# A change to a kernel

A Trainium2 kernel in raw Bass. Each change is traced through the code before it is run; then its result is given, and at the end why.

## The inputs

From the reference program:

~~~python
kernel_name = 'mk_seq_preln_d1_jaxref_r4_d07f15'
_drawn_inputs = setup_inputs
def setup_inputs(seed: int=0):
    np.random.seed(seed)
    _w = jnp.asarray
    def _L0_attn_setup():
        import jax, jax.numpy as jnp
        import numpy as np
        D_MODEL = 256
        NUM_HEADS = 16
        D_HEAD = 64
        N_CTX = 512
        BATCH = 2
        SEQ = 512
        NEG = 10000000000.0
        key = jax.random.key(seed)
        kx, kk, kq, kv, ko = jax.random.split(key, 5)
        s = 1.0 / np.sqrt(D_MODEL)
        x = jax.random.normal(kx, (BATCH, SEQ, D_MODEL), dtype=jnp.float32)
        W_K = jax.random.normal(kk, (NUM_HEADS, D_HEAD, D_MODEL), dtype=jnp.float32) * s
        W_Q = jax.random.normal(kq, (NUM_HEADS, D_HEAD, D_MODEL), dtype=jnp.float32) * s
        W_V = jax.random.normal(kv, (NUM_HEADS, D_HEAD, D_MODEL), dtype=jnp.float32) * s
        W_O = jax.random.normal(ko, (D_MODEL, D_HEAD * NUM_HEADS), dtype=jnp.float32) * s
        return {'x': x, 'W_K': W_K, 'W_Q': W_Q, 'W_V': W_V, 'W_O': W_O}
    _L0_attn_in = _L0_attn_setup()
    def _L0_ffn_setup():
        import jax, jax.numpy as jnp
        import numpy as np
        NUM_EXPERTS = 8
        TOP_K = 2
        D_MODEL = 256
        EXPERT_CAP = 128
        B, S = (4, 512)
        key = jax.random.key(seed)
        ks = jax.random.split(key, 4)
        scale = 1.0 / np.sqrt(D_MODEL)
        x = jax.random.normal(ks[0], (B, S, D_MODEL), dtype=jnp.float32)
        gate_w = jax.random.normal(ks[1], (D_MODEL, NUM_EXPERTS), dtype=jnp.float32) * scale
        w1 = jax.random.normal(ks[2], (NUM_EXPERTS, D_MODEL, EXPERT_CAP), dtype=jnp.float32) * scale
        b1 = jnp.zeros((NUM_EXPERTS, EXPERT_CAP), dtype=jnp.float32)
        w2 = jax.random.normal(ks[3], (NUM_EXPERTS, EXPERT_CAP, D_MODEL), dtype=jnp.float32) * (1.0 / np.sqrt(EXPERT_CAP))
        b2 = jnp.zeros((NUM_EXPERTS, D_MODEL), dtype=jnp.float32)
        return {'x': x, 'gate_w': gate_w, 'w1': w1, 'b1': b1, 'w2': w2, 'b2': b2}
    _L0_ffn_in = _L0_ffn_setup()
    _d = {'L0_attn_x': _L0_attn_in['x'], 'L0_attn_W_K': _L0_attn_in['W_K'], 'L0_attn_W_Q': _L0_attn_in['W_Q'], 'L0_attn_W_V': _L0_attn_in['W_V'], 'L0_attn_W_O': _L0_attn_in['W_O'], 'L0_ffn_gate_w': _L0_ffn_in['gate_w'], 'L0_ffn_w1': _L0_ffn_in['w1'], 'L0_ffn_b1': _L0_ffn_in['b1'], 'L0_ffn_w2': _L0_ffn_in['w2'], 'L0_ffn_b2': _L0_ffn_in['b2']}
    _x0 = _d['L0_attn_x']
    _d['L0_attn_x'] = jax.random.normal(jax.random.fold_in(jax.random.key(seed), 1), (8, 512, 256), dtype=_x0.dtype)
    del _x0
    return _d
def setup_inputs(seed=0):
    import zlib
    import numpy as np
    out = dict(_drawn_inputs(seed))
    spreads = {'L0_ffn_b1': (0.0, 0.1), 'L0_ffn_b2': (0.0, 0.1)}
    factors = {}
    for name, (base, spread) in spreads.items():
        noise = np.random.default_rng([zlib.crc32(name.encode()), seed]).standard_normal(out[name].shape)
        drawn = base * np.exp(spread * noise) if base else spread * noise
        out[name] = jnp.asarray(drawn.astype(out[name].dtype))
    for name, factor in factors.items():
        out[name] = (out[name] * factor).astype(out[name].dtype)
    return out
~~~

## The kernel

This version passes the check below. Parts that the changes do not touch are left out, as marked.

~~~python
from contextlib import ExitStack
import itertools
import concourse.bass as bass
from concourse import mybir
ALU = mybir.AluOpType
ACT = mybir.ActivationFunctionType
AX = mybir.AxisListType
F32 = mybir.dt.float32
F32R = mybir.dt.float32r
I32 = mybir.dt.int32
U32 = mybir.dt.uint32
P = 128
# ... lines 13 to 18 left out
def need(eng, sem, count):
    if count > 0:
        eng.wait_ge(sem, count)
def build_layer(nc, x, wq_t, wk_t, wv_t, wo_t, gate_w, w1, b1_t, w2, b2, out):
    NB, SEQ, D = x.shape
    F = wq_t.shape[1]
    NE, _, CAP = w1.shape
    DH = 64
    NH = F // DH
    NPAIR = NH // 2
    NT = SEQ // P
    NC = D // P
# ... lines 31 to 33 left out
    SW = P * NT * (NT + 1) // 2
    WSZ = NC * F
    NS = NSPARSE
# ... lines 37 to 40 left out
    PT_AT = {0: 0, 1: 512, 3: 896, 2: 1024}
# ... lines 42 to 85 left out
    GB = 2 * P
    REGION = NS * SEQ + GB
# ... lines 88 to 97 stand in the diff
        def bank(name):
            return ctx.enter_context(nc.psum_tensor(name, [P, BANK], F32))
        def sem(name):
            return ctx.enter_context(nc.semaphore(name))
# ... lines 102 to 108 stand in the diff
        s_sb = sb("s_sb", [P, 2, SW])
        pt_sb = sb("pt_sb", [P, 2, 2, SW])
# ... lines 111 to 113 left out
        earlier = sb("earlier", [P, P], F32R)
        ones = sb("ones", [P, 1], F32R)
        bn_parts = sb("bn_parts", [P, NT, 6])
        bn_mv = sb("bn_mv", [P, NT, 2])
# ... lines 118 to 120 left out
        euler = sb("euler", [P, 1])
# ... lines 122 to 129 stand in the diff
        mv_moe = sb("mv_moe", [P, NT, 2])
# ... lines 131 to 134 left out
        before = sb("before", [P, NE, NE])
# ... lines 136 to 141 left out
        tok_w = sb("tok_w", [P, NB, NT])
        counts = sb("counts", [P, 33])
# ... lines 144 to 150 stand in the diff
            return w_part(i, part)[:, a * SEQ:(a + 1) * SEQ]
# ... lines 152 to 158 left out
        w1_both = w_split[:, 4 * WSZ:6 * WSZ].rearrange("p (r n) -> p r n", r=2)
        w2_both = w_split[:, 2 * WSZ:4 * WSZ].rearrange("p (r n) -> p r n", r=2)
# ... lines 161 to 166 stand in the diff
        b2_raw = spare[:, 768:768 + D]
        h_sb = [s_sb[:, r, 0:SEQ] for r in range(2)]
        h_sel = [pt_sb[:, 1, r, 0:SEQ] for r in range(2)]
        xmT = zT[:, :, 0:NC, :]
# ... lines 171 to 182 stand in the diff
                return spare
# ... lines 184 to 193 left out
        up_bank = [kq_bank, pt_bank[0]]
# ... lines 195 to 197 left out
        xgT_bank = sc_bank[0:2]
        hg_bank = [kq_bank[:, 0:GB], sc_bank[2][:, 0:GB]]
# ... lines 200 to 204 left out
        d_small = sem("d_small")
        d_w1, d_w2, d_b2, d_b2lo = sem("d_w1"), sem("d_w2"), sem("d_b2"), sem("d_b2lo")
        d_dup = sem("d_dup")
        d_out = sem("d_out")
# ... lines 209 to 215 left out
        sc_ready, sc_masked = sem("sc_ready"), sem("sc_masked")
        exp_done, inv_done, p_ready = sem("exp_done"), sem("inv_done"), sem("p_ready")
        pt_ready, pt_copied = sem("pt_ready"), sem("pt_copied")
# ... lines 219 to 223 left out
        d_scatter = sem("d_scatter")
        helper_step = sem("helper_step")
        tab_step = sem("tab_step")
        d_pad = sem("d_pad")
        gates_hi, gates_lo, pick_ready = sem("gates_hi"), sem("gates_lo"), sem("pick_ready")
        moe_w_hi, zero_set = sem("moe_w_hi"), sem("zero_set")
        w1_lo, w2_lo, b2_lo = sem("moe_w1_lo"), sem("moe_w2_lo"), sem("moe_b2_lo")
# ... lines 231 to 256 stand in the diff
            if unit[0:2] == ("mxt", NB - 1):
# ... lines 258 to 263 left out
        def x_tiles(b, t, n):
            return x_sb[:, (b * NT + t) * D:(b * NT + t + n) * D]
        block = ctx.enter_context(nc.Block())
        @block.sync
        def _(sp):
# ... lines 269 to 275 left out
            def duplicate(pair):
                sp.wait_ge(kq_lo, 2 * pair + 1)
                need(sp, d_dup, 32 * pair)
                for head, (src, dst) in enumerate(((0, 64), (64, 0))):
                    sp.dma_start(k_dup[dst:dst + 64, pair % 2, head, :, :].bitcast(F32),
                                 k_dup[src:src + 64, pair % 2, head, :, :].bitcast(F32)).then_inc(d_dup, 16)
            duplicate(0)
            sp.wait_ge(w_lo, 2)
            for c in range(2):
# ... lines 285 to 296 stand in the diff
            for a in range(NT):
                sp.dma_start(w1_raw[:, a, :].rearrange("p (e c h) -> p e c h", e=2, c=NC),
                             w1[2 * a:2 * a + 2].rearrange("e (c p) h -> p e c h", p=P)).then_inc(d_w1, 16)
# ... lines 300 to 311 stand in the diff
                sp.dma_start(w2_raw[:, a, :].rearrange("p (e d) -> p e d", e=2),
                             w2[2 * a:2 * a + 2].rearrange("e p d -> p e d")).then_inc(d_w2, 16)
# ... lines 314 to 357 stand in the diff
            pool.memset(minus_half[:, :], -0.5).then_inc(const_set, 1)
# ... lines 359 to 364 left out
            pool.affine_select(out=ident[:, :], in_=ident[:, :], compare_op=ALU.not_equal, fill=1.0,
                               base=0, pattern=[[-1, P]], channel_multiplier=1).then_inc(const_set, 1)
            pool.affine_select(out=mask[:, SEQ - P:SEQ], in_=mask[:, SEQ - P:SEQ], compare_op=ALU.is_ge,
# ... lines 368 to 373 stand in the diff
                pool.wait_ge(pool_step, b + 1)
                pool.tensor_tensor(rstd[:, :], var_eps[:, :], minus_half[:, :], ALU.pow).then_inc(rstd_ready, 1)
            def rsqrt_moe(b):
                pool.wait_ge(ln_moe_step, 2 * b + 2)
                pool.tensor_scalar(var_moe[:, :], mv_moe[:, :, 1], EPS, None, ALU.add).then_inc(moe_pool_step, 1)
# ... lines 379 to 381 left out
            def shift(b):
# ... lines 383 to 397 left out
            def scatter(r, sent):
# ... lines 399 to 405 stand in the diff
                    pool.wait_ge(moe_w_hi, a // 2 + 1)
                    pool.tensor_tensor(w_quarter(2, 1, a), w1_raw[:, a, :],
                                       w_quarter(2, 0, a).bitcast(F32), ALU.subtract).then_inc(w1_lo, 1)
            def w2_low(parts):
                for a in parts:
                    pool.wait_ge(moe_w_hi, a // 2 + 3)
                    pool.tensor_tensor(w_quarter(1, 1, a), w2_raw[:, a, :],
                                       w_quarter(1, 0, a).bitcast(F32), ALU.subtract).then_inc(w2_lo, 1)
# ... lines 414 to 416 left out
            for b in range(NB):
                for h in range(NH):
# ... lines 419 to 422 left out
                    if h == 6 and b == 0:
                        pool.iota(counts[:, 0:32].bitcast(I32), [[1, 32]], base=0, channel_multiplier=0)\
# ... lines 425 to 430 stand in the diff
                        rsqrt_moe(b - 1)
# ... lines 432 to 434 left out
                        w2_low(W2_LO_IN[h])
# ... lines 436 to 482 stand in the diff
                act.wait_ge(landed, count)
                act.activation(dst, src, ACT.Copy).then_inc(done, 1)
            def attention_weight_hi(i, count=16):
                weight_hi(w_raw[i], w_part(i, 0).rearrange("p (c f) -> p c f", c=2), d_w[i], count, w_hi)
            def xnt_hi(unit, bank=aux_bank):
                act.wait_ge(aux_ready, aux_at[unit] + 1)
                act.activation(unit_parts(unit)[:, 0, unit[2], :], bank[:, :], ACT.Copy).then_inc(xn_hi, 1)
            def take_unit(unit, bank=aux_bank):
                kind, b, n = unit
# ... lines 492 to 527 left out
            def z_part(pair):
                act.wait_ge(z_ready, pair + 1)
                need(act, aux_ready, z_used(pair % NPAIR, pair // NPAIR))
                act.activation(zT[:, 0, pair % HALF, :], z_bank[:, :], ACT.Copy).then_inc(z_hi, 1)
            def gate_exp(r):
                act.wait_ge(route_step, routed(r, HEAD))
# ... lines 534 to 540 stand in the diff
# ... lines 541 to 560 left out
            for b in range(NB):
                for h in range(NH):
# ... lines 563 to 591 left out
                    if head == 0:
                        for t in range(NT):
# ... lines 594 to 608 stand in the diff
                act.activation(hg_parts[j % 2][0], hg[j % 2], ACT.Copy).then_inc(hg_hi, 1)
            def use_gelu():
                act.activation(var_eps[:, 0:1], b1_sb[:, 0:1], ACT.Gelu)
            last_head, last_pair = NH * NB - 1, NPAIR * NB - 1
# ... lines 613 to 622 stand in the diff
                act.wait_ge(selT_made, m + 1)
                for t in range(NT):
                    act.activation(selT[m][32 * t:32 * t + 32, t * P:(t + 1) * P],
                                   selT_bank[32 * t:32 * t + 32, 0:P], ACT.Copy).then_inc(selT_ready, 1)
            def normalise_moe(t):
# ... lines 628 to 640 stand in the diff
                    selT_copy(0)
                if j in NORM_IN:
# ... lines 643 to 647 left out
            for m in range(ND):
                for e in range(NE):
# ... lines 650 to 656 stand in the diff
                    act.activation(h_hi[e % 2], h_sel[e % 2], ACT.Copy).then_inc(h_hi_ready, 1)
# ... lines 658 to 660 left out
        def _(dve):
# ... lines 662 to 689 left out
            def normalise(b):
# ... lines 691 to 697 stand in the diff
# ... lines 698 to 700 left out
# ... lines 701 to 707 stand in the diff
                parts, u = unit_parts(unit), unit[2]
                dve.wait_ge(xn_hi, split_at[unit] + 1)
                dve.tensor_tensor(parts[:, 1, u, :], bank[:, :], parts[:, 0, u, :].bitcast(F32),
                                  ALU.subtract).then_inc(aux_free, 1)
# ... lines 712 to 759 left out
                def link(ins):
                    step[0] += 1
                    ins.then_inc(route_step, 1)
                    dve.wait_ge(route_step, step[0])
# ... lines 764 to 795 left out
            def select(r, part=None):
# ... lines 797 to 812 left out
                else:
                    need(dve, selT_made, r - NS)
                    link(dve.tensor_scalar(sel_pad[:, :, 0:2 * NE].rearrange("p t (r e) -> p t r e", r=2),
                                           rank.unsqueeze(2).broadcast_to([P, NT, 2, NE]), 1.5, None, ALU.is_lt))
            def token_weights(r):
# ... lines 818 to 823 stand in the diff
                dve.wait_ge(aux_ready, n + 1)
                dve.tensor_tensor(logit[:, :, :], place_part[:, 0:NT, :], base[:, :].unsqueeze(1).broadcast_to(tile_bc),
                                  ALU.add).then_inc(route_step, 1)
                dve.wait_ge(route_step, routed(r, SELECT) + 1)
                dve.tensor_tensor(base[:, :], base[:, :], place_part[:, NT, :], ALU.add).then_inc(aux_free, 1)
            def slots(r):
                link = linker(r, SLOTS, 1)
                at = logit[:, :, :]
                dve.wait_ge(aux_free, aux_at["places", r, 0] + 1)
                link(dve.tensor_tensor(at, at, sel[:, :, :].bitcast(F32), ALU.mult))
# ... lines 834 to 840 stand in the diff
                dve.tensor_scalar(earlier[:, :], mask[:, SEQ - P:SEQ], 0.0, None, ALU.is_lt).then_inc(helper_step, 1)
                dve.tensor_scalar(ones[:, :], mask[:, 0:1], 0.0, None, ALU.is_equal).then_inc(helper_step, 1)
                dve.wait_ge(helper_step, 3)
# ... lines 844 to 850 stand in the diff
                    dve.wait_ge(tab_step, done[0])
                def room(at, *shape):
                    size = 1
                    for n in shape:
                        size *= n
                    space = spare[:, at:at + size]
                    return space if len(shape) == 1 else space.rearrange("p (a b) -> p a b", b=shape[1])
                expert, block_no, channel = counts[:, 0:NE], counts[:, 0:NBLK], counts[:, 32:33]
                most = NS * SEQ // GB
                number, limit, blocks, first, end = (room(32 * i, n) for i, n in
# ... lines 861 to 870 stand in the diff
                    link(dve.tensor_scalar(limit, counts[:, 0:most], float(GB), None, ALU.mult))
                    link(dve.tensor_tensor(over, number.unsqueeze(2).broadcast_to([P, NE, most]),
# ... lines 873 to 888 left out
                if part == 3:
                    link(dve.tensor_scalar(owner, owner, float(NE - 1), None, ALU.min))
                    link(dve.tensor_copy(tab_exp, owner))
                    link(dve.tensor_copy(tab_end, base[:, :]))
                    link(dve.tensor_scalar(hot[:, 0:1], channel, float(NE), None, ALU.subtract))
# ... lines 894 to 911 stand in the diff
# ... lines 912 to 922 left out
            for b in range(NB):
                for h in range(NH):
# ... lines 925 to 967 left out
                    if b == 0 and h == 8:
                        weight_lo(gate_raw[:, :, :], gates_w[:, :, 0, :], gates_w[:, :, 1, :], gates_hi, 1, gates_lo)
                    if b == NB - 1 and h in TABLES_IN:
# ... lines 971 to 992 stand in the diff
# ... lines 993 to 1007 left out
                if j == LOGITS_BESIDE + 2:
# ... lines 1009 to 1015 stand in the diff
                for t in range(NT):
# ... lines 1017 to 1033 stand in the diff
                    last = dve.scalar_tensor_tensor(
                        x_tiles(NS + m, t, 1), y_bank[t // 2][:, (t % 2) * D:(t % 2) * D + D],
                        tok_w[:, NS + m, t:t + 1], x_tiles(NS + m, t, 1), ALU.mult, ALU.add)
                    if t % 2 == 1:
                        last.then_inc(res_ready, 1)
            for m in range(ND):
                for e in range(NE):
# ... lines 1041 to 1060 left out
                        select(NS + 1)
# ... lines 1062 to 1068 stand in the diff
                terms = [(s[i], v[j]) for s, v in pairs for i, j in ((0, 0), (0, 1), (1, 0))]
                for n, (s, v) in enumerate(terms):
                    last = pe.matmul(out_ap, s, v, start=(n == 0), stop=(n == len(terms) - 1))
                return last
# ... lines 1073 to 1181 left out
            for b in range(NB):
                for h in range(NH):
# ... lines 1184 to 1226 left out
                        k_or_q(pair + 1, wq, 1)
# ... lines 1228 to 1248 stand in the diff
                need(pe, yg_ready, j - 1)
                for s in range(2):
                    y = yg_bank[j % 2][:, s * D:(s + 1) * D]
                    pe.matmul(y, block_hot[:, j:j + 1].broadcast_to([P, P]), b2s[0], start=True, stop=False)
                    parts = [hg_parts[j % 2][r][:, s * P:(s + 1) * P] for r in range(2)]
# ... lines 1254 to 1314 left out
            def down(n):
                m, e = n // NE, n % NE
                pe.wait_ge(h_lo_ready, n + 1)
                for t in range(NT):
# ... lines 1319 to 1324 left out
                    for i, j in ((0, 0), (0, 1), (1, 0)):
                        last = pe.matmul(y, h[i], w2s[j][:, e, :], start=False,
# ... lines 1327 to 1332 stand in the diff
# ... lines 1333 to 1368 left out
~~~

## The check

Each version is built for the chip and then run in the instruction-level simulator with its race detector on. The run must end, and the outputs must be finite and agree with the reference within bounds. A version can fail by a data race, a semaphore race, a deadlock, NaN or inf, wrong values, a read of memory that it has not written, or a refusal by the build. The simulator fills memory that was never written with NaN and refuses most reads of bytes that still belong to an earlier tile. The race detector takes semaphore waits and drains, with what follows from them, as order. Queue order serves between TensorE's matmuls and transposes, except in the row-tile case below; on another engine it does not order a compute instruction's write after an earlier compute instruction's read, whatever the distance. It also counts as data races, when nothing orders them, two engines on one PSUM bank and 32-partition quadrant, reads included; two matmuls from different row tiles of one tiling mode into one bank and quadrant; and two Pool instructions in which different Q7 cores both read or both write the same 16 partitions, the cores being counted from each operand's start partition. A wait on an engine's compute instruction covers its earlier compute instructions. Most reads of SBUF or PSUM bytes last written under another tensor's name are refused, padding included.

## Change 1, to the kernel above

~~~diff
--- before.py
+++ after.py
@@ -88,10 +88,12 @@
     NBLK = 2 * NS * SEQ // GB + NE - 1
     SPARE_ROWS = (NE - 1) * GB
     NROWS = NE * REGION + SPARE_ROWS
-    NXG = NYG = 4
-    TAB, TAB_ALL = 21, 30
-    xs = nc.dram_tensor("grouped_x", [NROWS, D], F32, kind="Internal").ap()
-    ys = nc.dram_tensor("grouped_y", [NBLK * GB, D], F32, kind="Internal").ap()
+    NXG, NYG, NROUTE = 4, 10, 14
+    TAB, TAB_ALL = 21, 24
+    xs = nc.dram_tensor("grouped_x", [NROWS, D + 1], F32, kind="Internal").ap()
+    ys = nc.dram_tensor("token_y", [2 * NS * SEQ + (2 * NE - 1) * GB, D], F32, kind="Internal").ap()
+    def weight_slot(e):
+        return 4 * e - (15 if e >= 4 else 0)
     with ExitStack() as ctx:
         def sb(name, shape, dt=F32):
             return ctx.enter_context(nc.sbuf_tensor(name, shape, dt))
@@ -102,7 +104,7 @@
         x_sb = sb("x_sb", [P, NB * NT * D])
         w_split = sb("w_split", [P, 4 * 2 * WSZ], F32R)
         xnT = sb("xnT", [P, 2, 2, NC, SEQ], F32R)
-        xn = sb("xn", [P, NT, D])
+        xn = sb("xn", [P, NT, D + 1])
         k_dup = sb("k_dup", [P, 2, 2, 2, SEQ], F32R)
         q_stk = sb("q_stk", [P, 2, 2, SEQ], F32R)
         v_sb = sb("v_sb", [P, NT, F])
@@ -122,8 +124,8 @@
         neg_max = sb("neg_max", [P, 2, NT])
         row_sum = sb("row_sum", [P, 2, NT])
         row_inv = sb("row_inv", [P, 2, NT])
-        b1_sb = sb("b1_sb", [P, NE])
-        b1_now = sb("b1_now", [P, 2])
+        b1_sb = sb("b1_sb", [P, weight_slot(NE - 1) + 1])
+        route = sb("route", [P, NROUTE, 2], U32)
         gate_raw = sb("gate_raw", [P, NC, NE])
         gates_w = sb("gates_w", [P, NC, 2, NE], F32R)
         pick = sb("pick", [P, NE], F32R)
@@ -144,7 +146,7 @@
         base = sb("base", [P, NE])
         place = sb("place", [P, 2, NT])
         tab_int = sb("tab_int", [P, 2 * NBLK + NE], I32)
-        index = sb("index", [P, NS, NT, 2], U32)
+        index = sb("index", [P, NT, 2], U32)
         def w_part(i, part):
             return w_split[:, (2 * i + part) * WSZ:(2 * i + part + 1) * WSZ]
         def w_quarter(i, part, a):
@@ -161,6 +163,9 @@
         b2s = [w_part(0, 0)[:, r * D:(r + 1) * D] for r in range(2)]
         selT = [w_part(0, 0)[:, 2 * D + r * SEQ:2 * D + (r + 1) * SEQ] for r in range(2)]
         block_hot = earlier[:, 0:NBLK]
+        free_route = tok_w[:, :, :].rearrange("p b t -> p (b t)")[:, 0:2 * (NE - 1)]
+        pad_route = gate_raw[:, :, :].rearrange("p c e -> p (c e)")
+        tab_slot = counts[:, 0:NBLK].bitcast(I32)
         tab_row, tab_exp, tab_end = (tab_int[:, i * NBLK:(i + 1) * NBLK if i < 2 else 2 * NBLK + NE] for i in range(3))
         w1_raw = w2_raw = v_sb[:, :, 0:SEQ]
         spare = xn[:, :, :].rearrange("p t d -> p (t d)")
@@ -171,12 +176,14 @@
         h_hi = [k_dup[:, 0, r, 0, :] for r in range(2)]
         h_lo = [k_dup[:, 0, r, 1, :] for r in range(2)]
         xg = [xnT[:, 1, i // 2, i % 2, :].bitcast(F32) for i in range(NXG)]
-        xgT = [[k_dup[:, 1, i, r, :] for r in range(2)] for i in range(2)]
+        xgT = [s_sb[:, i, SEQ:2 * SEQ] for i in range(2)]
         hg_parts = [[q_stk[:, 1, i, r * GB:(r + 1) * GB] for r in range(2)] for i in range(2)]
-        w1_now = [q_stk[:, 0, i, :] for i in range(2)]
+        w1_now = [s_sb[:, i, 2 * SEQ:2 * SEQ + NC * CAP] for i in range(2)]
         done_pt = pt_sb[:, 0, :, :].rearrange("p a n -> p (a n)")
         hg = [done_pt[:, i * GB:(i + 1) * GB] for i in range(2)]
-        yg = [done_pt[:, 2 * GB + i * 2 * D:2 * GB + (i + 1) * 2 * D] for i in range(NYG)]
+        yg = ([done_pt[:, 2 * GB + i * 2 * D:2 * GB + (i + 1) * 2 * D] for i in range(4)]
+              + [v_sb[:, t, SEQ:2 * SEQ] for t in range(NT)] + [pt_sb[:, 1, r, SEQ:2 * SEQ] for r in range(2)])
+        v_flat = v_sb[:, :, :].rearrange("p t f -> p (t f)")
         got = [v_sb[:, 2 * i:2 * i + 2, :].rearrange("p a n -> p (a n)") for i in range(2)]
         def rank_space(r):
             if r >= NS:
@@ -231,26 +238,27 @@
         d_xg = [sem(f"d_xg{i}") for i in range(NXG)]
         d_yg = [sem(f"d_yg{i}") for i in range(NYG)]
         w1_copied = sem("w1_copied")
-        xgT_ready, xgT_hi, xgT_lo = sem("xgT_ready"), sem("xgT_hi"), sem("xgT_lo")
+        xgT_ready, xgT_copied = sem("xgT_ready"), sem("xgT_copied")
+        d_w1_raw = sem("d_w1_raw")
+        pad_set, route_set = sem("pad_route_set"), sem("route_set")
         hg_up, hg_ready, hg_hi, hg_lo = sem("hg_up"), sem("hg_ready"), sem("hg_hi"), sem("hg_lo")
         yg_down, yg_ready = sem("yg_down"), sem("yg_ready")
         d_got = [sem(f"d_got{i}") for i in range(2)]
-        d_last = [sem(f"d_last{t}") for t in range(NT)]
         got_sum, got_used = sem("got_sum"), sem("got_used")
         up_ready, h_ready, mask_ready = sem("up_ready"), sem("h_ready"), sem("mask_ready")
         h_sel_ready, h_hi_ready, h_lo_ready = sem("h_sel_ready"), sem("h_hi_ready"), sem("h_lo_ready")
         y_ready, res_ready = sem("y_ready"), sem("res_ready")
         selT_made, selT_ready = sem("selT_made"), sem("selT_ready")
         GATES_BESIDE, COMPARE_BESIDE, SELECT_BESIDE, WEIGHTS_BESIDE = 1, 2, (3, 4), 8
-        STATS_BESIDE, RSQRT_IN, NORM_IN, MXT_IN, LOGITS_BESIDE = (5, 6, 7), 8, (11, 12, 13, 14), (17, 19), 22
+        STATS_BESIDE, RSQRT_IN, NORM_IN, MXT_IN, LOGITS_BESIDE = (5, 6, 7), 5, (13, 14, 15, 16), (19, 21), 24
         SELT_IN = 6
         GATES_AT, SELECT_AT, SELT_AT = 0, 1, 3
-        COMBINE_AT = {(0, 4): 0, (0, 7): 1, (1, 2): 2, (1, 5): 3, (1, 7): 4}
-        TABLES_IN = (6, 7, 8, 9, 10, 11)
+        COMBINE_AT = {(0, 5): 0, (0, 7): 1, (1, 1): 2, (1, 3): 3, (1, 5): 4, (1, 6): 5}
+        TABLES_IN = (6, 7, 8, 9, 10)
         W1_HI_IN, W2_HI_IN = {10: 0, 11: 1}, {13: 0, 14: 1}
         W1_LO_IN, W2_LO_IN = {11: (0, 1), 12: (2, 3)}, {13: (0, 1), 14: (2, 3)}
-        SENT = list(itertools.product(range(NT), range(2)))
-        SENT_IN = {3: SENT[0:3], 4: SENT[3:6], 5: SENT[6:8]}
+        SENT = [(t, k) for k in range(2) for t in range(NT)]
+        SENT_IN = {3: SENT[0:4], 4: SENT[4:6], 5: SENT[6:8]}
         def divides_on_pool(b, h):
             return not (b == 0 and h < 2)
         def unit_parts(unit):
@@ -285,12 +293,21 @@
                 sp.dma_start(w_raw[3][:, c, :].rearrange("p (g d) -> p g d", g=NG // 2),
                              wo_t[c * (F // 2):(c + 1) * (F // 2), :].rearrange("(g p) d -> p g d", p=P))\
                   .then_inc(d_w[3], 16)
-            sp.dma_start(b1_sb[:, :], b1_t).then_inc(d_small, 16)
+            for e in (0, 4):
+                first = weight_slot(e)
+                sp.dma_start(b1_sb[:, first:first + 13:4].unsqueeze(2), b1_t[:, e:e + 4].unsqueeze(2),
+                             allow_slow_non_contiguous=True)\
+                  .then_inc(d_small, 16)
             sp.dma_start(gate_raw[:, :, :], gate_w.rearrange("(c p) e -> p c e", p=P)).then_inc(d_small, 16)
             duplicate(1)
             for b in range(2, NB):
                 sp.dma_start(x_tiles(b, 0, NT).rearrange("p (t d) -> p t d", t=NT),
                              x[b].rearrange("(t p) d -> p t d", p=P)).then_inc(d_x, 16)
+            sp.wait_ge(pad_set, 1)
+            for i in range(NE - 1):
+                at = NE * REGION + i * GB
+                sp.dma_start(xs[at:at + GB, D:D + 1].rearrange("(s p) d -> p s d", p=P),
+                             free_route[:, 2 * i:2 * i + 2].unsqueeze(2), allow_slow_non_contiguous=True).then_inc(d_pad, 16)
             for pair in range(2, NPAIR * NB - 2):
                 duplicate(pair)
             sp.wait_ge(z_ready, NPAIR * (NB - 1) + HALF)
@@ -300,12 +317,16 @@
             duplicate(NPAIR * NB - 2)
             zeros = mask[:, 0:D]
             sp.wait_ge(tab_step, TAB)
-            sp.dma_start(xs[NE * REGION:NROWS, :].rearrange("(s p) d -> p s d", p=P),
+            sp.wait_ge(pad_set, 2)
+            sp.dma_start(xs[NE * REGION:NROWS, 0:D].rearrange("(s p) d -> p s d", p=P),
                          zeros.unsqueeze(1).broadcast_to([P, SPARE_ROWS // P, D])).then_inc(d_pad, 16)
             for e in range(NE):
                 end = sp.value_load(tab_end[0:1, e:e + 1], min_val=e * REGION, max_val=e * REGION + NS * SEQ)
-                sp.dma_start(xs[bass.ds(end, GB), :].rearrange("(s p) d -> p s d", p=P),
+                sp.dma_start(xs[bass.ds(end, GB), 0:D].rearrange("(s p) d -> p s d", p=P),
                              zeros.unsqueeze(1).broadcast_to([P, 2, D])).then_inc(d_pad, 16)
+                sp.dma_start(xs[bass.ds(end, GB), D:D + 1].rearrange("(s p) d -> p s d", p=P),
+                             pad_route[:, 2 * e:2 * e + 2].unsqueeze(2), allow_slow_non_contiguous=True)\
+                  .then_inc(d_pad, 16)
             duplicate(NPAIR * NB - 1)
             for a in range(NT):
                 sp.wait_ge(w1_lo, a + 1)
@@ -314,44 +335,61 @@
             def load_block(j):
                 row = sp.value_load(tab_row[0:1, j:j + 1], min_val=0, max_val=NROWS - GB)
                 need(sp, xgT_ready, j - NXG + 1)
-                sp.dma_start(xg[j % NXG], xs[bass.ds(row, GB), :].rearrange("(p s) d -> p (s d)", s=2))\
-                  .then_inc(d_xg[j % NXG], 16)
-            def store_block(j):
-                sp.wait_ge(yg_ready, j + 1)
-                sp.dma_start(ys[j * GB:(j + 1) * GB, :].rearrange("(p s) d -> p (s d)", s=2), yg[j % NYG])\
-                  .then_inc(d_yg[j % NYG], 16)
+                sp.dma_start(xg[j % NXG].rearrange("p (s d) -> p s d", s=2),
+                             xs[bass.ds(row, GB), 0:D].rearrange("(p s) d -> p s d", s=2)).then_inc(d_xg[j % NXG], 16)
+                if j >= NROUTE:
+                    old = j - NROUTE
+                    sp.wait_ge(d_yg[old % NYG], 32 * (old // NYG + 1))
+                sp.dma_start(route[:, j % NROUTE, :].bitcast(F32).unsqueeze(2),
+                             xs[bass.ds(row, GB), D:D + 1].rearrange("(p s) d -> p s d", s=2),
+                             allow_slow_non_contiguous=True).then_inc(d_xg[j % NXG], 16)
+            def load_w1_again(parts):
+                for a in parts:
+                    sp.wait_ge(w2_lo, a + 1)
+                    for i in range(2):
+                        sp.dma_start(w1_raw[:, a, i * NC * CAP:(i + 1) * NC * CAP].rearrange("p (c h) -> p c h", c=NC),
+                                     w1[a + 4 * i].rearrange("(c p) h -> p c h", p=P)).then_inc(d_w1_raw, 16)
             sp.wait_ge(d_scatter, 16 * 2 * NT * NS)
-            sp.wait_ge(d_pad, 16 * (NE + 1))
+            sp.wait_ge(d_pad, 16 * (3 * NE))
             sp.wait_ge(kq_ready, 2 * NPAIR * NB)
             for j in range(NXG):
                 load_block(j)
+            load_w1_again((0, 1))
             sp.wait_ge(zero_set, 1)
             for t in range(NT):
                 sp.dma_start(b2_raw[32 * t:32 * t + NE, :], b2).then_inc(d_b2, 16)
+            load_w1_again((2, 3))
             sp.wait_ge(b2_lo, 1)
             for t in range(NT):
                 sp.dma_start(b2s[0][32 * t + NE:32 * t + 2 * NE, :].bitcast(F32),
                              b2s[1][32 * t:32 * t + NE, :].bitcast(F32)).then_inc(d_b2lo, 16)
-            load_block(NXG)
-            for j in range(NBLK):
-                if j + NXG + 1 < NBLK:
-                    load_block(j + NXG + 1)
-                store_block(j)
+            for j in range(NXG, NBLK):
+                load_block(j)
             def store_result(b):
                 sp.dma_start(out[b].rearrange("(t p) d -> p t d", p=P),
                              x_tiles(b, 0, NT).rearrange("p (t d) -> p t d", t=NT)).then_inc(d_out, 16)
-            for b in range(NS - 1):
-                if b == 3:
+            def load_results(r):
+                need(sp, got_used, r - 1)
+                for k in range(2):
+                    at = (k * NS + r) * SEQ
+                    sp.dma_start(got[r % 2][:, k * NT * D:(k + 1) * NT * D].rearrange("p (t d) -> p t d", t=NT),
+                                 ys[at:at + SEQ, :].rearrange("(t p) d -> p t d", p=P)).then_inc(d_got[r % 2], 16)
+            for i in range(NYG):
+                sp.wait_ge(d_yg[i], 32 * len(range(i, NBLK, NYG)))
+            load_results(0)
+            load_results(1)
+            for r in range(NS):
+                sp.wait_ge(got_used, r + 1)
+                if r + 2 < NS:
+                    load_results(r + 2)
+                store_result(r)
+                if r == 2:
                     sp.wait_ge(res_ready, 2)
                     store_result(NS)
-                sp.wait_ge(got_used, b + 1)
-                store_result(b)
-            sp.wait_ge(res_ready, 4)
-            store_result(NS + 1)
             for u in range(2):
-                sp.wait_ge(got_used, NS + u)
-                sp.dma_start(out[NS - 1][u * 2 * P:(u + 1) * 2 * P, :].rearrange("(t p) d -> p t d", p=P),
-                             x_tiles(NS - 1, 2 * u, 2).rearrange("p (t d) -> p t d", t=2)).then_inc(d_out, 16)
+                sp.wait_ge(res_ready, 3 + u)
+                sp.dma_start(out[NB - 1][u * 2 * P:(u + 1) * 2 * P, :].rearrange("(t p) d -> p t d", p=P),
+                             x_tiles(NB - 1, 2 * u, 2).rearrange("p (t d) -> p t d", t=2)).then_inc(d_out, 16)
             sp.wait_ge(d_out, 16 * (NB + 1))
         @block.gpsimd
         def _(pool):
@@ -368,6 +406,7 @@
                                fill=-NEG, base=0, pattern=[[-1, P]], channel_multiplier=1).then_inc(const_set, 1)
             pool.affine_select(out=before[:, :, :], in_=before[:, :, :], compare_op=ALU.is_ge, fill=0.0,
                                base=-1, pattern=[[1, NE], [-1, NE]], channel_multiplier=0).then_inc(const_set, 1)
+            pool.iota(free_route.bitcast(I32), [[P, 2 * (NE - 1)]], base=2 * NS * SEQ + NE * GB, channel_multiplier=1)                .then_inc(pad_set, 1)
             def rsqrt(b):
                 pool.wait_ge(ln_step, 2 * b + 2)
                 pool.tensor_scalar(var_eps[:, :], bn_mv[:, :, 1], EPS, None, ALU.add).then_inc(pool_step, 1)
@@ -399,7 +438,12 @@
                 if sent[0] == SENT[0]:
                     pool.wait_ge(route_step, routed(r, SLOTS))
                 for t, k in sent:
-                    pool.indirect_dma_start(xs, bass.IndirectOffsetOnAxis(ap=index[:, r, t, k:k + 1], axis=0),
+                    if t == 0:
+                        need(pool, d_scatter, 16 * NT * (2 * r + k))
+                        pool.iota(xn[:, :, D:D + 1].bitcast(I32), [[P, NT], [0, 1]], base=(k * NS + r) * SEQ,
+                                  channel_multiplier=1).then_inc(route_set, 1)
+                        pool.wait_ge(route_set, 2 * r + k + 1)
+                    pool.indirect_dma_start(xs, bass.IndirectOffsetOnAxis(ap=index[:, t, k:k + 1], axis=0),
                                             xn[:, t, :], None).then_inc(d_scatter, 16)
             def w1_low(parts):
                 for a in parts:
@@ -425,6 +469,10 @@
                             .then_inc(const_set, 1)
                         pool.iota(counts[:, 32:33].bitcast(I32), [[0, 1]], base=0, channel_multiplier=1)\
                             .then_inc(const_set, 1)
+                    if h == 10 and b == 0:
+                        pool.wait_ge(gates_lo, 1)
+                        pool.iota(pad_route.bitcast(I32), [[P, 2 * NE]], base=2 * NS * SEQ, channel_multiplier=1)\
+                            .then_inc(pad_set, 1)
                     if h in SENT_IN and 0 <= b - 2 < NS:
                         scatter(b - 2, SENT_IN[h])
                     if h == 9 and b > 0:
@@ -436,47 +484,19 @@
                     if h == 14 and b == NB - 1:
                         pool.wait_ge(aux_ready, aux_at["mxt", NB - 2, 1] + 1)
                         pool.memset(b2_raw, 0.0).then_inc(zero_set, 1)
-            def block_weights(j):
-                e = pool.value_load(tab_exp[0:1, j:j + 1], min_val=0, max_val=NE - 1)
-                if j == 0:
-                    pool.wait_ge(sc_ready, 3 * (NH * NB - 2))
-                    pool.wait_ge(w1_lo, 4)
-                need(pool, hg_up, j - 1)
-                need(pool, hg_ready, j - 1)
-                pool.tensor_copy(b1_now[:, j % 2:j % 2 + 1], b1_sb[:, bass.ds(e, 1)])
-                pool.tensor_copy(w1_now[j % 2].rearrange("p (r n) -> p r n", r=2),
-                                 w1_both[:, :, bass.ds(e * (NC * CAP), NC * CAP)]).then_inc(w1_copied, 1)
-            def hidden_lo(j):
-                pool.wait_ge(hg_hi, j + 1)
-                pool.tensor_tensor(hg_parts[j % 2][1], hg[j % 2], hg_parts[j % 2][0].bitcast(F32), ALU.subtract)\
-                    .then_inc(hg_lo, 1)
+            def block_scatter(j):
+                pool.wait_ge(yg_ready, j + 1)
+                pool.wait_ge(d_xg[j % NXG], 32 * (j // NXG + 1))
+                for i in range(2):
+                    pool.indirect_dma_start(ys, bass.IndirectOffsetOnAxis(ap=route[:, j % NROUTE, i:i + 1], axis=0),
+                                            yg[j % NYG][:, i * D:(i + 1) * D], None).then_inc(d_yg[j % NYG], 16)
             pool.wait_ge(moe_w_hi, 5)
             pool.tensor_tensor(b2s[1], b2_raw, b2s[0].bitcast(F32), ALU.subtract).then_inc(b2_lo, 1)
-            pool.wait_ge(tab_step, TAB)
-            block_weights(0)
-            block_weights(1)
-            hidden_lo(0)
             for j in range(NBLK):
-                if j + 2 < NBLK:
-                    block_weights(j + 2)
-                if j + 1 < NBLK:
-                    hidden_lo(j + 1)
+                block_scatter(j)
                 if j == RSQRT_IN:
                     rsqrt_moe(NB - 1)
                     shift(NB - 1)
-            def gather(r):
-                need(pool, got_used, r - 1)
-                for t in range(NT):
-                    for k in range(2):
-                        at = (k * NT + t) * D
-                        pool.indirect_dma_start(got[r % 2][:, at:at + D], None, ys,
-                                                bass.IndirectOffsetOnAxis(ap=index[:, r, t, k:k + 1], axis=0))\
-                            .then_inc(d_last[t] if r == NS - 1 else d_got[r % 2], 16)
-            pool.wait_ge(tab_step, TAB_ALL)
-            for i in range(NYG):
-                pool.wait_ge(d_yg[i], 16 * len(range(i, NBLK, NYG)))
-            for r in range(NS):
-                gather(r)
         @block.scalar
         def _(act):
             def weight_hi(src, dst, landed, count, done):
@@ -534,7 +554,7 @@
                 act.activation(gate[:, :, :], logit[:, :, :], ACT.Exp).then_inc(route_exp, 1)
             def prepare_experts(b, h):
                 if b == 0 and h == 7:
-                    weight_hi(gate_raw[:, :, :], gates_w[:, :, 0, :], d_small, 32, gates_hi)
+                    weight_hi(gate_raw[:, :, :], gates_w[:, :, 0, :], d_small, 48, gates_hi)
                     for t in range(NT):
                         r = slice(32 * t, 32 * t + 32)
                         last = act.activation(pick[r, :], ident[r, 32 * t:32 * t + NE], ACT.Copy)
@@ -594,15 +614,19 @@
                             take_unit(("v0", 0, t), start_bank[t % 2])
                         attention_weight_hi(3, 32)
                     prepare_experts(b, h)
-            def xg_hi(j):
-                act.wait_ge(xgT_ready, j + 1)
+            slots = []
+            def block_weights(j):
+                slots.append(act.value_load(tab_slot[0:1, j:j + 1], min_val=0, max_val=weight_slot(NE - 1)))
+                if j < 2:
+                    act.wait_ge(pt_ready, 3 * (NH * NB - 1 + j))
+                    act.wait_ge(d_w1_raw, 16 * NE)
                 need(act, hg_up, j - 1)
-                act.activation(xgT[j % 2][0], xgT_bank[j % 2][:, :], ACT.Copy).then_inc(xgT_hi, 1)
+                act.activation(w1_now[j % 2], v_flat[:, bass.ds(slots[j] * (NC * CAP), NC * CAP)], ACT.Copy)\
+                   .then_inc(w1_copied, 1)
             def hidden(j):
                 act.wait_ge(hg_up, j + 1)
-                act.wait_ge(w1_copied, j + 1)
                 need(act, hg_lo, j - 1)
-                act.activation(hg[j % 2], hg_bank[j % 2], ACT.Gelu, bias=b1_now[:, j % 2:j % 2 + 1])\
+                act.activation(hg[j % 2], hg_bank[j % 2], ACT.Gelu, bias=b1_sb[:, bass.ds(slots[j], 1)])\
                    .then_inc(hg_ready, 1)
                 act.wait_ge(hg_ready, j + 1)
                 need(act, yg_down, j - 1)
@@ -613,10 +637,11 @@
             z_part(last_pair - 1)
             pt_copy(last_head, 0)
             pt_copy(last_head, 1)
-            xg_hi(0)
+            act.wait_ge(tab_step, TAB_ALL)
+            block_weights(0)
             pt_copy(last_head, 2)
-            xg_hi(1)
             use_gelu()
+            block_weights(1)
             z_part(last_pair)
             hidden(0)
             def selT_copy(m):
@@ -628,13 +653,13 @@
                 act.wait_ge(shift_ready, 1)
                 act.wait_ge(b2_lo, 1)
                 act.wait_ge(route_step, routed(NS, SELECT))
-                last = act.activation(xn[:, t, :], x_tiles(NB - 1, t, 1), ACT.Identity,
+                last = act.activation(xn[:, t, 0:D], x_tiles(NB - 1, t, 1), ACT.Identity,
                                       bias=shift_moe[:, t:t + 1], scale=rstd_moe[:, t:t + 1])
                 if t == NT - 1:
                     last.then_inc(xm_ready, 1)
             for j in range(NBLK):
                 if j + 2 < NBLK:
-                    xg_hi(j + 2)
+                    block_weights(j + 2)
                 if j + 1 < NBLK:
                     hidden(j + 1)
                 if j == SELT_IN + 1:
@@ -650,7 +675,7 @@
                     n = m * NE + e
                     act.wait_ge(up_ready, n + 1)
                     need(act, h_sel_ready, n - 1)
-                    act.activation(h_sb[e % 2], up_bank[e % 2][:, :], ACT.Gelu, bias=b1_sb[:, e:e + 1])\
+                    act.activation(h_sb[e % 2], up_bank[e % 2][:, :], ACT.Gelu, bias=b1_sb[:, weight_slot(e):weight_slot(e) + 1])\
                        .then_inc(h_ready, 1)
                     act.wait_ge(h_sel_ready, n + 1)
                     need(act, y_ready, n - 1)
@@ -691,7 +716,7 @@
                 dve.wait_ge(rstd_ready, b + 1)
                 need(dve, d_scatter, 16 * 2 * NT * min(max(b - 2, 0), NS))
                 for t in range(NT):
-                    last = dve.tensor_scalar(xn[:, t, :], x_tiles(b, t, 1), bn_mv[:, t, 0:1],
+                    last = dve.tensor_scalar(xn[:, t, 0:D], x_tiles(b, t, 1), bn_mv[:, t, 0:1],
                                              rstd[:, t:t + 1], ALU.subtract, ALU.mult)
                 last.then_inc(xn_ready, 1)
             def normalise_moe(b):
@@ -701,7 +726,7 @@
                 else:
                     dve.wait_ge(d_scatter, 16 * 2 * NT * NS)
                 for t in range(NT):
-                    last = dve.tensor_scalar(xn[:, t, :], x_tiles(b, t, 1), mv_moe[:, t, 0:1],
+                    last = dve.tensor_scalar(xn[:, t, 0:D], x_tiles(b, t, 1), mv_moe[:, t, 0:1],
                                              rstd_moe[:, t:t + 1], ALU.subtract, ALU.mult)
                 last.then_inc(xm_ready, 1)
             def xnt_lo(unit, bank=aux_bank):
@@ -818,6 +843,8 @@
                 link = linker(r, WEIGHTS)
                 chosen = sel[:, :, :].bitcast(F32) if r < NS else sel_pad[:, :, 0:NE]
                 link(dve.tensor_tensor(gate[:, :, :], gate[:, :, :], chosen, ALU.mult))
+                if r == 0:
+                    dve.wait_ge(d_pad, 16 * (NE - 1))
                 link(dve.tensor_reduce(tok_w[:, r, :], gate[:, :, :], AX.X, ALU.add))
             def take_places(r):
                 n = aux_at["places", r, 0]
@@ -834,7 +861,8 @@
                 link(dve.tensor_reduce(place[:, 0, :], at, AX.X, ALU.max))
                 link(dve.tensor_reduce(place[:, 1, :], at, AX.X, ALU.add))
                 link(dve.tensor_tensor(place[:, 1, :], place[:, 1, :], place[:, 0, :], ALU.subtract))
-                link(dve.tensor_copy(index[:, r, :, :].rearrange("p t k -> p k t"), place[:, :, :]))
+                need(dve, d_scatter, 16 * 2 * NT * r)
+                link(dve.tensor_copy(index[:, :, :].rearrange("p t k -> p k t"), place[:, :, :]))
             def constants():
                 dve.wait_ge(const_set, 11)
                 dve.tensor_copy(counts[:, :], counts[:, :].bitcast(I32)).then_inc(helper_step, 1)
@@ -844,7 +872,7 @@
                 dve.tensor_scalar(base[:, :], counts[:, 0:NE], float(REGION), None, ALU.mult).then_inc(helper_step, 1)
                 dve.wait_ge(helper_step, 4)
             def block_tables(part):
-                done = [(0, 5, 10, 15, TAB, 26)[part]]
+                done = [(0, 5, 10, 15, TAB)[part]]
                 def link(ins):
                     done[0] += 1
                     ins.then_inc(tab_step, 1)
@@ -861,10 +889,6 @@
                                                      enumerate((NE, most, NE, NE, NE)))
                 owner, passed, hot = room(160, NBLK), room(224, NBLK), room(288, 2)
                 over, ahead, past = room(320, NE, most), room(448, NE, NE), room(512, NBLK, NE)
-                start, shift, jump = room(32, NE), room(96, NE), room(0, NE - 1)
-                row, move = room(320, NS * NT * 2), room(384, NS * NT * 2)
-                beyond = room(512, NS * NT * 2, NE - 1)
-                where = index[:, :, :, :].rearrange("p b t k -> p (b t k)")
                 if part == 0:
                     dve.wait_ge(d_scatter, 16 * 2 * NT * NS)
                     link(dve.scalar_tensor_tensor(number, expert, -float(REGION), base[:, :], ALU.mult, ALU.add))
@@ -894,18 +918,9 @@
                     link(dve.tensor_scalar(past[:, :, 0], owner, channel, None, ALU.is_equal))
                     link(dve.scalar_tensor_tensor(block_hot, owner, hot[:, 0:1], past[:, :, 0], ALU.is_equal, ALU.add))
                 if part == 4:
-                    link(dve.tensor_scalar(start, expert, float(REGION), None, ALU.mult))
-                    link(dve.scalar_tensor_tensor(shift, first, float(GB), start, ALU.mult, ALU.subtract))
-                    link(dve.tensor_tensor(jump, shift[:, 1:NE], shift[:, 0:NE - 1], ALU.subtract))
-                    link(dve.tensor_copy(row, where))
-                    link(dve.tensor_tensor(beyond, row.unsqueeze(2).broadcast_to([P, NS * NT * 2, NE - 1]),
-                                           start[:, 1:NE].unsqueeze(1).broadcast_to([P, NS * NT * 2, NE - 1]), ALU.is_ge))
-                if part == 5:
-                    link(dve.tensor_tensor(beyond, beyond, jump.unsqueeze(1).broadcast_to([P, NS * NT * 2, NE - 1]),
-                                           ALU.mult))
-                    link(dve.tensor_reduce(move, beyond, AX.X, ALU.add))
-                    link(dve.tensor_tensor(row, row, move, ALU.add))
-                    link(dve.tensor_copy(where, row))
+                    link(dve.tensor_scalar(past[:, :, 1], owner, 3.5, -15.0, ALU.is_gt, ALU.mult))
+                    link(dve.scalar_tensor_tensor(passed, owner, 4.0, past[:, :, 1], ALU.mult, ALU.add))
+                    link(dve.tensor_copy(tab_slot, passed))
             dve.wait_ge(d_x0, 16)
             stats(0)
             normalise(0)
@@ -971,22 +986,31 @@
                         block_tables(TABLES_IN.index(h))
                     if b == NB - 1 and h == 11:
                         normalise_moe(b - 1)
-            def xg_lo(j):
-                dve.wait_ge(xgT_hi, j + 1)
-                dve.tensor_tensor(xgT[j % 2][1], xgT_bank[j % 2][:, :], xgT[j % 2][0].bitcast(F32), ALU.subtract)\
-                   .then_inc(xgT_lo, 1)
+            def xg_copy(j):
+                if j < 2:
+                    dve.wait_ge(pt_ready, 3 * (NH * NB - 1 + j))
+                dve.wait_ge(xgT_ready, j + 1)
+                need(dve, hg_up, j - 1)
+                dve.tensor_copy(xgT[j % 2], xgT_bank[j % 2][:, :]).then_inc(xgT_copied, 1)
+            def hidden_lo(j):
+                dve.wait_ge(hg_hi, j + 1)
+                dve.tensor_tensor(hg_parts[j % 2][1], hg[j % 2], hg_parts[j % 2][0].bitcast(F32), ALU.subtract)\
+                   .then_inc(hg_lo, 1)
             def block_output(j):
                 dve.wait_ge(yg_down, j + 1)
-                need(dve, d_yg[j % NYG], 16 * (j // NYG))
+                need(dve, d_yg[j % NYG], 32 * (j // NYG))
                 dve.tensor_copy(yg[j % NYG], yg_bank[j % 2][:, :]).then_inc(yg_ready, 1)
             last_pair = NPAIR * NB - 1
             z_part(last_pair - 1)
-            xg_lo(0)
-            xg_lo(1)
+            xg_copy(0)
+            xg_copy(1)
             z_part(last_pair)
+            hidden_lo(0)
             for j in range(NBLK):
                 if j + 2 < NBLK:
-                    xg_lo(j + 2)
+                    xg_copy(j + 2)
+                if j + 1 < NBLK:
+                    hidden_lo(j + 1)
                 if j == 0:
                     for u in range(2):
                         add_output(("o1", NB - 1, u), end_bank[u])
@@ -1009,7 +1033,7 @@
                     route_head(NB - 1)
             def combine(r):
                 parts = got[r % 2]
-                dve.wait_ge(d_got[r % 2], 16 * 2 * NT * (r // 2 + 1))
+                dve.wait_ge(d_got[r % 2], 32 * (r // 2 + 1))
                 dve.tensor_tensor(parts[:, 0:NT * D], parts[:, 0:NT * D], parts[:, NT * D:2 * NT * D], ALU.add)\
                    .then_inc(got_sum, 1)
                 dve.wait_ge(got_sum, r + 1)
@@ -1017,17 +1041,6 @@
                     last = dve.scalar_tensor_tensor(x_tiles(r, t, 1), parts[:, t * D:(t + 1) * D], tok_w[:, r, t:t + 1],
                                                     x_tiles(r, t, 1), ALU.mult, ALU.add)
                 last.then_inc(got_used, 1)
-            def combine_last(r):
-                parts = got[r % 2]
-                for t in range(NT):
-                    first, second = (parts[:, (k * NT + t) * D:(k * NT + t + 1) * D] for k in range(2))
-                    dve.wait_ge(d_last[t], 16 * 2)
-                    dve.tensor_tensor(first, first, second, ALU.add).then_inc(got_sum, 1)
-                    dve.wait_ge(got_sum, r + 1 + t)
-                    last = dve.scalar_tensor_tensor(x_tiles(r, t, 1), first, tok_w[:, r, t:t + 1], x_tiles(r, t, 1),
-                                                    ALU.mult, ALU.add)
-                    if t % 2 == 1:
-                        last.then_inc(got_used, 1)
             def result(m, tiles):
                 dve.wait_ge(y_ready, NE * (m + 1))
                 for t in tiles:
@@ -1062,7 +1075,6 @@
                     if (m, e) in COMBINE_AT:
                         combine(COMBINE_AT[m, e])
             result(ND - 1, range(NT))
-            combine_last(NS - 1)
         @block.tensor
         def _(pe):
             def split_product(out_ap, pairs):
@@ -1228,21 +1240,21 @@
                     if h % 2 == 1 and pair + 2 < NPAIR * NB:
                         k_or_q(pair + 2, wk, 0)
             def block_transposes(j):
-                pe.wait_ge(d_xg[j % NXG], 16 * (j // NXG + 1))
-                need(pe, xgT_lo, j - 1)
+                pe.wait_ge(d_xg[j % NXG], 32 * (j // NXG + 1))
+                need(pe, xgT_copied, j - 1)
                 for c in range(NC):
                     for s in range(2):
                         last = pe.transpose(xgT_bank[j % 2][:, c * GB + s * P:c * GB + (s + 1) * P],
                                             xg[j % NXG][:, s * D + c * P:s * D + (c + 1) * P], ident[:, :])
                 last.then_inc(xgT_ready, 1)
             def block_up(j):
-                pe.wait_ge(xgT_lo, j + 1)
+                pe.wait_ge(xgT_copied, j + 1)
                 pe.wait_ge(w1_copied, j + 1)
                 need(pe, hg_ready, j - 1)
-                split_product(hg_bank[j % 2],
-                              [([w1_now[j % 2][:, (r * NC + c) * CAP:(r * NC + c + 1) * CAP] for r in range(2)],
-                                [xgT[j % 2][r][:, c * GB:(c + 1) * GB] for r in range(2)]) for c in range(NC)])\
-                    .then_inc(hg_up, 1)
+                for c in range(NC):
+                    last = pe.matmul(hg_bank[j % 2], w1_now[j % 2][:, c * CAP:(c + 1) * CAP],
+                                     xgT[j % 2][:, c * GB:(c + 1) * GB], start=(c == 0), stop=(c == NC - 1))
+                last.then_inc(hg_up, 1)
             def block_down(j):
                 expert = pe.value_load(tab_exp[0:1, j:j + 1], min_val=0, max_val=NE - 1)
                 pe.wait_ge(hg_lo, j + 1)
@@ -1327,6 +1339,7 @@
                                          stop=(e == NE - 1 and t % 2 == 1 and i == 1))
                 last.then_inc(y_ready, 1)
             pe.wait_ge(hg_ready, NBLK)
+            pe.wait_ge(w1_lo, 4)
             pe.wait_ge(pick_ready, 1)
             pe.wait_ge(z_lo, NPAIR * NB)
             pe.wait_ge(aux_free, aux_at["o1", NB - 1, 1] + 1)
~~~

### Trace

1. Hunks in order.
 - `NYG` 4→10, new `NROUTE=14`, `TAB_ALL` 30→24. `xs` gains column D, `ys` becomes a token-ordered buffer, and `weight_slot` is new.
 - `xn` gains a column. `b1_sb` is widened, `b1_now` dropped, `route` added, and `index` loses its batch axis.
 - New views: `free_route` on `tok_w`, `pad_route` on `gate_raw`, `tab_slot` on `counts`.
 - `xgT` and `w1_now` move to `s_sb`. `yg` also takes `v_sb` and `pt_sb[:,1]`.
 - Semaphores: `xgT_copied`, `d_w1_raw`, `pad_set`, `route_set`. `d_last` is removed.
 - Schedule constants shift.
 - SP: split b1 loads, route padding, route loads, w1 reload, result loads.
 - Pool: iotas and `block_scatter`; `block_weights`, `hidden_lo` and `gather` leave it.
 - ACT: `block_weights` and a bias at a register offset.
 - DVE: `xg_copy`, `hidden_lo`, shorter tables, no `combine_last`.
 - PE: plain fp32 up product and `wait_ge(w1_lo, 4)`.

2. Sizes. With NB=8 and ND=2, NS=6, so NBLK=24+7=31. `ys` has 6144+15·256=9984 rows. `pad_route` covers 6144..8191 (16 columns of 128). `free_route` starts at 6144+2048=8192 and has 14 columns, ending at 9983. The ranges are disjoint and in bounds. SBUF per partition: xn +16, b1_sb +24, b1_now −8, route +112, index −160 bytes, which is a net decrease.

3. `weight_slot` gives 0,4,8,12 for e=0..3 and 1,5,9,13 for e=4..7. `load_w1_again` puts `w1[a+4*i]` at `w1_raw[:, a, i*256:...]`, which is flat offset (4a+i)·256 in `v_flat`. The b1 slices `0:13:4` and `1:14:4` hit the same slots. The table computes 4·owner, minus 15 when owner > 3.5. All three agree.

4. `tok_w` holds `free_route` first. Could `token_weights(0)` overwrite it under the DMA? `dve.wait_ge(d_pad, 16 * (NE - 1))` needs 112, exactly the seven DMAs. Later `d_pad` increments come after `tab_step` reaches 21, which follows this DVE wait. The final count is 7+1+16=24=3·NE. `gate_raw` is reused only after `gates_lo`, and the DVE instruction behind that waited for `gates_hi`. Both old readers are covered.

5. Scatter to `xs`. `SENT` now lists four tiles for k=0, then four for k=1. At t=0 Pool waits `16 * NT * (2 * r + k)`: for r=0, 0 then 64; for r=5, 640 then 704. Every earlier DMA read of column D is finished, and `route_set` orders the iota before the issue. The value (k·6+r)·512+128t+p matches `at` in `load_results`. The single `index` is rewritten only after `16 * 2 * NT * r`. Closed.

6. With the row pitch at 257, `b2_raw` (flat 768..1023) spans the end of xn tile 2 and most of tile 3. Could `normalise_moe(2)` on ACT destroy it? Each tile waits `b2_lo` 1, which follows the Pool read, itself behind the fifth `moe_w_hi`. The earlier memset waits for the last mxt unit of batch 6, which covers all tiles. `room` stays below 760. How `rank_space` users slice `spare` is left out.

7. Tables: part 4 starts at 21 and adds three links, reaching 24. It runs at h=10, before `normalise_moe` at h=11 overwrites `owner`. `tab_slot` is written last, after `expert` and `block_no` have been read. ACT waits for 24 before its first `value_load`. PE's `tab_exp` load used to be covered through Pool's `w1_copied`; that increment is now ACT's, and ACT has waited for the tables.

8. `s_sb` reuse: columns 512..1023 and 1024..1279 fit SW=1280. Slot 0 last holds head 126, slot 1 head 127. Both writers wait for `pt_ready` 381 or 384, three per head, so PE has read the probabilities. In steady state both wait `hg_up` ≥ j−1, the product of block j−2. `h_sb` uses 0..511 and is disjoint.

9. w1 reload: part a waits `w2_lo` ≥ a+1, so Pool has read that raw quarter, and ACT before it through `moe_w_hi`. Eight DMAs give 128=16·NE. Does ACT's wait for 128 close a cycle? SP needs `w2_lo` 4 and `zero_set`, both from Pool by h=14, and issues parts 2 and 3 before it waits for `b2_lo`. No later ACT instruction is needed.

10. Block loads: two DMAs per block, 32 on `d_xg[j%4]`. Could block 4 help satisfy Pool's wait for block 0? `load_block(4)` waits `xgT_ready` 1, and PE had waited for the full 32. The Trainium skill's DMA page warns about two DMAs in flight sharing a semaphore; only the full total of both is used here, so the warning is met. At j=14 SP waits `d_yg[0]` ≥ 32 before reusing route slot 0; at j=30, old=16 and `d_yg[6]` ≥ 64. Blocks 0 and 16 therefore have their offsets consumed.

11. `yg`: ten 512-column buffers; `done_pt` uses 512+4·512=2560 exactly. `v_sb[:, t, 512:1024]` never meets the reloaded w1 in 0..511. DVE passed `z_part(last_pair)` before writing any, so attention reads are done. Block 10 waits `d_yg[0]` ≥ 32. Row 2p+s is kept through load, transpose, down and scatter; real tokens have distinct destinations and padding goes beyond 6143. Spare-row assignment per block is left out.

12. Stall check. Pool stops after block 5 in `rsqrt_moe` until DVE finishes the statistics at j=7. DVE needs no `d_yg` before j=10, so it gets there. On DVE, `hidden_lo(1)` now precedes `add_output` of o1; it needs ACT `hidden(1)`, hence `hg_up` 2. PE's opening order is left out; the printed wait for `aux_free` o1 follows the block phase. In steady state `xg_copy(j+2)` needs `hg_up` j+1, then `hidden_lo(j+1)`, then `block_output(j)`: no printed back edge.

13. Results: SP waits for 32·4 on `d_yg[0]` (blocks 0,10,20,30) and 32·3 on the others. `got` overlays finished `yg` and w1. `load_results(r+2)` follows `got_used` r+1; all six combines are listed. Output DMAs: six, one, two, total nine, matching `NB + 1`.

14. Operands. The fp32 product has both sides F32, 256 columns in one bank. The new DVE and ACT operands are in SBUF, or PSUM for reads. Is `bias=b1_sb[:, bass.ds(slots[j], 1)]` legal? The Trainium skill's ScalarE page allows a per-partition `[128,1]` pointer bias but does not say whether its address may come from a register. Printed code cannot settle that, and it remains the main build risk. ACT's loaded values are also live over about three blocks.

15. Weighing: no ordering, count or value fault was found. The riskiest new memory access is the write into `s_sb` for `xgT` and `w1_now`, closed by `wait_ge(pt_ready, 3 * (NH * NB - 1 + j))`. What remains is the register-held bias address, then the unseen PE order. The forecast is a pass, with a build refusal as the leading alternative.

Verdict before the run: it passes the check (chance of passing: 70 in 100).

### Result

The version passed the check.

## Why change 1 passed

A near version failed with a data race:

~~~text
RaceCondition: Single-core race (core 0)
WRITE(token_y) without proper synchronization with prior op WRITE(token_y) that updates d_yg3 to 32, but this WRITE only waited on d_yg3 >= 0. Both are SDMA packets (numbered per (queue, engine) ring, over the whole run, in the order their producers registered them): prior is packet #55 on SWDGE queue 0 (qPoolDynamic) engine 0; current is packet #60 on SWDGE queue 0 (qPoolDynamic) engine 13: different SDMA engines of one queue, and nothing but a waited semaphore orders packets across engines. Remedy: wait the earlier DMA's semaphore before issuing the later one, or keep every packet of one des [cut]
[cut]
~~~

From that version to this one:

~~~diff
--- before.py
+++ after.py
@@ -92,5 +92,5 @@
     TAB, TAB_ALL = 21, 24
     xs = nc.dram_tensor("grouped_x", [NROWS, D + 1], F32, kind="Internal").ap()
-    ys = nc.dram_tensor("token_y", [2 * NS * SEQ + GB, D], F32, kind="Internal").ap()
+    ys = nc.dram_tensor("token_y", [2 * NS * SEQ + (2 * NE - 1) * GB, D], F32, kind="Internal").ap()
     def weight_slot(e):
         return 4 * e - (15 if e >= 4 else 0)
@@ -126,5 +126,4 @@
         row_inv = sb("row_inv", [P, 2, NT])
         b1_sb = sb("b1_sb", [P, weight_slot(NE - 1) + 1])
-        pad_route = sb("pad_route", [P, 2], I32)
         route = sb("route", [P, NROUTE, 2], U32)
         gate_raw = sb("gate_raw", [P, NC, NE])
@@ -165,4 +164,6 @@
         selT = [w_part(0, 0)[:, 2 * D + r * SEQ:2 * D + (r + 1) * SEQ] for r in range(2)]
         block_hot = earlier[:, 0:NBLK]
+        free_route = tok_w[:, :, :].rearrange("p b t -> p (b t)")[:, 0:2 * (NE - 1)]
+        pad_route = gate_raw[:, :, :].rearrange("p c e -> p (c e)")
         tab_slot = counts[:, 0:NBLK].bitcast(I32)
         tab_row, tab_exp, tab_end = (tab_int[:, i * NBLK:(i + 1) * NBLK if i < 2 else 2 * NBLK + NE] for i in range(3))
@@ -304,9 +305,8 @@
                              x[b].rearrange("(t p) d -> p t d", p=P)).then_inc(d_x, 16)
             sp.wait_ge(pad_set, 1)
-            no_token = pad_route[:, :].bitcast(F32).unsqueeze(2)
             for i in range(NE - 1):
                 at = NE * REGION + i * GB
-                sp.dma_start(xs[at:at + GB, D:D + 1].rearrange("(s p) d -> p s d", p=P), no_token,
-                             allow_slow_non_contiguous=True).then_inc(d_pad, 16)
+                sp.dma_start(xs[at:at + GB, D:D + 1].rearrange("(s p) d -> p s d", p=P),
+                             free_route[:, 2 * i:2 * i + 2].unsqueeze(2), allow_slow_non_contiguous=True).then_inc(d_pad, 16)
             for pair in range(2, NPAIR * NB - 2):
                 duplicate(pair)
@@ -318,4 +318,5 @@
             zeros = mask[:, 0:D]
             sp.wait_ge(tab_step, TAB)
+            sp.wait_ge(pad_set, 2)
             sp.dma_start(xs[NE * REGION:NROWS, 0:D].rearrange("(s p) d -> p s d", p=P),
                          zeros.unsqueeze(1).broadcast_to([P, SPARE_ROWS // P, D])).then_inc(d_pad, 16)
@@ -324,6 +325,6 @@
                 sp.dma_start(xs[bass.ds(end, GB), 0:D].rearrange("(s p) d -> p s d", p=P),
                              zeros.unsqueeze(1).broadcast_to([P, 2, D])).then_inc(d_pad, 16)
-                sp.dma_start(xs[bass.ds(end, GB), D:D + 1].rearrange("(s p) d -> p s d", p=P), no_token,
-                             allow_slow_non_contiguous=True)\
+                sp.dma_start(xs[bass.ds(end, GB), D:D + 1].rearrange("(s p) d -> p s d", p=P),
+                             pad_route[:, 2 * e:2 * e + 2].unsqueeze(2), allow_slow_non_contiguous=True)\
                   .then_inc(d_pad, 16)
             duplicate(NPAIR * NB - 1)
@@ -406,5 +407,5 @@
             pool.affine_select(out=before[:, :, :], in_=before[:, :, :], compare_op=ALU.is_ge, fill=0.0,
                                base=-1, pattern=[[1, NE], [-1, NE]], channel_multiplier=0).then_inc(const_set, 1)
-            pool.iota(pad_route[:, :], [[P, 2]], base=2 * NS * SEQ, channel_multiplier=1).then_inc(pad_set, 1)
+            pool.iota(free_route.bitcast(I32), [[P, 2 * (NE - 1)]], base=2 * NS * SEQ + NE * GB, channel_multiplier=1)                .then_inc(pad_set, 1)
             def rsqrt(b):
                 pool.wait_ge(ln_step, 2 * b + 2)
@@ -469,4 +470,8 @@
                         pool.iota(counts[:, 32:33].bitcast(I32), [[0, 1]], base=0, channel_multiplier=1)\
                             .then_inc(const_set, 1)
+                    if h == 10 and b == 0:
+                        pool.wait_ge(gates_lo, 1)
+                        pool.iota(pad_route.bitcast(I32), [[P, 2 * NE]], base=2 * NS * SEQ, channel_multiplier=1)\
+                            .then_inc(pad_set, 1)
                     if h in SENT_IN and 0 <= b - 2 < NS:
                         scatter(b - 2, SENT_IN[h])
@@ -839,4 +844,6 @@
                 chosen = sel[:, :, :].bitcast(F32) if r < NS else sel_pad[:, :, 0:NE]
                 link(dve.tensor_tensor(gate[:, :, :], gate[:, :, :], chosen, ALU.mult))
+                if r == 0:
+                    dve.wait_ge(d_pad, 16 * (NE - 1))
                 link(dve.tensor_reduce(tok_w[:, r, :], gate[:, :, :], AX.X, ALU.add))
             def take_places(r):
~~~

The weakest place is the padding rows that `block_scatter` also writes into `ys`. Two scatters on different `d_yg` semaphores can be in flight with no wait between them, so their rows must be disjoint. This version gives every padding slot its own row:
- `pad_route` fills 16 columns of 128 rows, 6144..8191, two columns per expert end.
- `free_route` fills 14 columns, 8192..9983, two per spare block.
- `ys` has 6144 + 15·256 = 9984 rows.

Real tokens use (k·6+r)·512+token, below 6144.

In the near version one `pad_route` of `[P, 2]` served every padding region, so all padding landed on rows 6144..6399 (`2 * NS * SEQ + GB`). Its message reports a write of `token_y` against an earlier one that raises `d_yg3` to 32, while the later "only waited on d_yg3 >= 0". The earlier is likely the second scatter of block 3, the later a padded block after it; the message does not name the blocks.

The deciding rule is in the message: "nothing but a waited semaphore orders packets across engines". The DMA page likewise says nothing orders DMAs across the 16 engines. The borrowed storage is kept right by `dve.wait_ge(d_pad, 16 * (NE - 1))`, 112 for seven DMAs, and by `pool.wait_ge(gates_lo, 1)`.

The trace in hindsight. The forecast was right. Step 2 decided it, with "The ranges are disjoint and in bounds"; its counts recount correctly. Step 11 did not carry the point through: "padding goes beyond 6143" holds for the near version too, and two padded blocks sharing a row was never asked.

Step 14 is loose, not false, in "live over about three blocks": `block_weights(j+2)` is followed by `hidden(j+1)`, and slot j+2 is last used by `hidden(j+2)` in the next trip, so two values are live at once. Its doubt over the register-held bias address is settled for the build and simulator; on a chip, not run.

Steps 6, 11 and 12 rest partly on left-out lines (`rank_space` users, spare-row assignment, PE's opening order); the pass removes them for this run.

To carry over. When indirect scatters stay in flight under several semaphores, check that dummy or padding destinations, as well as real ones, are distinct across every pair of DMAs without a wait between them.
